# A change to a kernel

A Trainium2 kernel in raw Bass. Each change is traced through the code before it is run; then its result is given, and at the end why.

## The inputs

From the reference program:

~~~python
kernel_name = 'mk_gnn_preln_d4_gnn_r16_d17e28'
~~~

The reference program's inputs, by name, type and shape:

~~~text
x: float32 [6250, 128]
src: int32 [200000]
dst: int32 [200000]
edge_type_8: int32 [200000]
node_type_4: int32 [6250]
L0_gnn_W_k: float32 [4, 128, 128]
L0_gnn_W_q: float32 [4, 128, 128]
L0_gnn_W_v: float32 [4, 128, 128]
L0_gnn_W_pre: float32 [4, 128, 128]
L0_gnn_W_a: float32 [4, 128, 128]
L0_gnn_rel_att: float32 [4, 8, 32, 32]
L0_gnn_rel_msg: float32 [4, 8, 32, 32]
L0_gnn_rel_pri: float32 [4, 8]
L0_gnn_skip: float32 [4]
L1_gnn_ln1_g: float32 [128]
L1_gnn_ln1_b: float32 [128]
L1_gnn_W: float32 [128, 128]
L1_gnn_att_src: float32 [4, 32]
L1_gnn_att_dst: float32 [4, 32]
L1_gnn_gat_b: float32 [128]
L1_gnn_ln2_g: float32 [128]
L1_gnn_ln2_b: float32 [128]
L1_gnn_w1: float32 [128, 256]
L1_gnn_b1: float32 [256]
L1_gnn_w2: float32 [256, 128]
L1_gnn_b2: float32 [128]
L2_gnn_weight: float32 [128, 128]
L2_gnn_bias: float32 [128]
L3_gnn_Wq: float32 [128, 128]
L3_gnn_Wk: float32 [128, 128]
L3_gnn_Wv: float32 [128, 128]
L3_gnn_Wo: float32 [128, 128]
L3_gnn_bo: float32 [128]
L3_gnn_W1: float32 [256, 128]
L3_gnn_b1: float32 [256]
L3_gnn_W2: float32 [128, 256]
L3_gnn_b2: float32 [128]
L3_gnn_bn1_w: float32 [128]
L3_gnn_bn1_b: float32 [128]
L3_gnn_bn2_w: float32 [128]
L3_gnn_bn2_b: float32 [128]
~~~

## The kernel

This version passes the check below. Parts that the changes do not touch are left out, as marked.

~~~python
from contextlib import ExitStack, contextmanager
import numpy as np
import concourse.bass as bass
from concourse import mybir
ALU = mybir.AluOpType
ACT = mybir.ActivationFunctionType
AX = mybir.AxisListType
F32 = mybir.dt.float32
BF16 = mybir.dt.bfloat16
I32 = mybir.dt.int32
P = 128
N = 6250
NT = -(-N // P)
NP = NT * P
TAIL = N - (NT - 1) * P
E = 200000
G = 4
GE = G * P
NG = -(-E // GE)
NV = -(-(NG + NT - 1) // G) * G
VC = 4
VP = NV // VC
# ... lines 23 to 29 stand in the diff
def bcast(ap, shape):
    return ap.unsqueeze(len(ap.shape)).broadcast_to(shape)
class Phase:
    def __init__(self, nc, name, ctx):
        self.nc, self.name, self.ctx, self.sems = nc, name, ctx, []
    def sb(self, name, shape, dt=F32):
        return self.ctx.enter_context(self.nc.sbuf_tensor(f"{self.name}_{name}", shape, dt))
    def ps(self, name, shape, dt=F32):
        return self.ctx.enter_context(self.nc.psum_tensor(f"{self.name}_{name}", shape, dt))
    def sem(self, name):
        self.sems.append(self.nc.alloc_semaphore(f"{self.name}_{name}"))
        return self.sems[-1]
# ... lines 42 to 50 left out
        self.eng, self.sem, self.n = eng, sem, 0
# ... lines 52 to 62 left out
def known(t, least):
    return not isinstance(t, int) or t >= least
class LayerNorm:
# ... lines 66 to 70 left out
    def vector(self, nc, dve):
        link = Chain(dve, self.steps)
# ... lines 73 to 83 left out
        last = nc.vector.tensor_tensor(self.out, self.out, bcast(self.rstd[:], shape), ALU.mult)
        if self.gamma is not None:
# ... lines 86 to 88 left out
            last = nc.vector.tensor_tensor(self.out, self.out, self.beta.unsqueeze(1).broadcast_to(rows), ALU.add)
# ... lines 90 to 95 left out
def plan_visits(nc, c, edge, dram, res):
    with phase(nc, "plan") as p:
        ends_i, ends_b, ends_f = p.sb("ends_i", [1, 2, NG], I32), p.sb("ends_b", [1, 2, NG], I32), p.sb("ends_f", [1, 2, NG])
# ... lines 99 to 104 left out
        dst_g, src_g, et_g = (p.sb(n, [VP, VC, GE], I32) for n in ("dst_g", "src_g", "et_g"))
        dl = p.sb("dl", [VP, GE])
        sq, hi, lo = (p.sb(n, [VP, GE], I32) for n in ("sq", "hi", "lo"))
        feat = p.sb("feat", [VP, 2, 5, GE], BF16)
        last, ia, ib = (p.sb(n, [VP, 2, GE]) for n in ("last", "ia", "ib"))
        flag = p.sb("flag", [VP, 2, GE], BF16)
        ps_first, ps_last = p.ps("ps_first", [P, 512]), p.ps("ps_last", [P, 512])
# ... lines 112 to 117 stand in the diff
        made, stored, turned, taken = (p.sem(n) for n in ("made", "stored", "turned", "taken"))
        block_row_in = p.sem("block_row_in")
        with nc.Block() as block:
            @block.sync
            def _(sp):
                sp.dma_start(ends_i[:], edge["ends"].rearrange("(o k) g -> o k g", o=1)).then_inc(loaded, 16)
# ... lines 124 to 127 left out
                with nc.allow_non_contiguous_dma(reason="a few hundred block numbers, once"):
                    sp.dma_start(dram["blocks"].rearrange("(c p) -> p c", c=VC), bvi[:]).then_inc(idx_stored, 16)
                sp.wait_ge(idx_stored, 16)
                sp.dma_start(res["blocks"][:], dram["blocks"].rearrange("(o v) -> o v", o=1)).then_inc(block_row_in, 16)
                for k in range(VC):
                    sp.wait_ge(made, k + 1)
                    sp.dma_start(dram["feat"][k * VP:(k + 1) * VP], feat[:, k % 2]).then_inc(stored, 16)
# ... lines 135 to 140 stand in the diff
                for k in range(VC):
                    for out, tab in ((dst_g, "dst"), (src_g, "src"), (et_g, "et")):
                        pool.indirect_dma_start(out[:, k, :], None, edge[tab],
                                                bass.IndirectOffsetOnAxis(ap=tvi[:, k:k + 1], axis=0)).then_inc(gathered[k], 16)
            @block.tensor
            def _(pe):
# ... lines 147 to 149 left out
                for k in range(VC):
# ... lines 151 to 153 left out
                    for ps, rows in zip(ps_t, (ia, ib, last)):
                        for g in range(G):
                            mm = nc.tensor.transpose(ps[:, g, :], rows[:, k % 2, g * P:(g + 1) * P], c["ident"][0:VP, 0:VP])
                    mm.then_inc(turned, 1)
            @block.vector
            def _(dve):
# ... lines 160 to 177 left out
                for k in range(VC):
                    link(nc.vector.tensor_scalar(junk[0:VP], csum[0:VP], vis[:, k:k + 1], 0.0, ALU.is_le, ALU.add,
                                                 accum_out=tv[:, k:k + 1]))
                    link(nc.vector.scalar_tensor_tensor(junk[0:VP], git[0:VP], tv[:, k:k + 1], base[0:VP],
                                                        ALU.is_equal, ALU.mult, accum_out=bv[:, k:k + 1]))
                link(nc.vector.tensor_tensor(bv[:], bv[:], vis[:], ALU.add))
                link(nc.vector.tensor_scalar(bv[:], bv[:], float(NT - 1), 0.0, ALU.min, ALU.max))
                link(nc.vector.tensor_scalar(shift[:], bv[:], -float(P), None, ALU.mult))
                link(nc.vector.tensor_copy(tvi[:], tv[:]))
                nc.vector.tensor_copy(bvi[:], bv[:]).then_inc(plan_ready, 1)
                dve.wait_ge(plan_ready, 1)
# ... lines 189 to 195 stand in the diff
                    s = k % 2
                    dve.wait_ge(gathered[k], 48)
                    if k >= 2:
                        dve.wait_ge(stored, 32 * (k - 1))
                    link(nc.vector.tensor_scalar(dl[:], dst_g[:, k, :], shift[:, k:k + 1], -1.0, ALU.add, ALU.max))
                    link(nc.vector.tensor_scalar(dl[:], dl[:], float(P), None, ALU.min))
                    link(nc.vector.tensor_tensor(sq[:], dl[:], dl[:], ALU.mult))
# ... lines 203 to 216 left out
def edge_pass(nc, name, c, dram, res, table, idx, width, heads, dot, softmax, acc, q=None, hist=None):
    hd = D // heads if heads else D
    hw = hd + 1
    aw = heads * hw if heads else D + 1
    weighted = heads > 0
    RING = 8
    SLOTS = 4
    with phase(nc, name) as p:
        rows = p.sb("rows", [P, RING, G, width])
# ... lines 226 to 239 stand in the diff
        drop, fade = p.sb("drop", [P, 2, 4]), p.sb("fade", [P, 2, 4])
        wv = p.sb("wv", [P, 2, G, aw])
        lo_hot, hi_hot = p.sb("lo_hot", [P, 2, G, P], BF16), p.sb("hi_hot", [P, 2, G, NT], BF16)
        ps_pick, ps_pick_t = p.ps("ps_pick", [P, GE]), p.ps("ps_pick_t", [P, GE])
        if dot:
            ps_q = [p.ps("ps_q0", [P, GE]), p.ps("ps_q1", [P, GE])]
        else:
            ps_hist = p.ps("ps_hist", [P, 512])
            ps_q = [p.ps("ps_q", [P, 512])] * 2
        ps_turn, ps_back = p.ps("ps_turn", [4, GE]), p.ps("ps_back", [P, 2, 256])
        ps_top, ps_sum = p.ps("ps_top", [P, 512]), p.ps("ps_sum", [P, 512])
        idx_in = [p.sem(f"idx_in{k}") for k in range(RING)]
        feat_in = [p.sem(f"feat_in{k}") for k in range(SLOTS)]
        seg_in = [p.sem(f"seg_in{k}") for k in range(SLOTS)]
# ... lines 254 to 264 stand in the diff
            with eng.Fori(1, NV // RING - 1) as it:
                for k in range(RING):
                    body(it * RING + k, k, it)
            for i in range(NV - RING, NV + 3):
                body(i, i % RING, i // RING)
        def at(i, k, it, d):
            if isinstance(i, int):
                if not 0 <= i + d < NV:
# ... lines 273 to 277 left out
        def block_of(eng, u):
            return eng.value_load(res["blocks"][0:1, bass.ds(u, 1)], min_val=0, max_val=NT - 1)
        wv4 = wv[:].rearrange("p s g (h w) -> p s g h w", w=hw) if weighted else None
        with nc.Block() as block:
            @block.sync
            def _(sp):
                def body(i, k, it):
                    if (v := at(i, k, it, 0)) is None:
                        return
                    u, s, t, s4, t4 = v
                    if known(u, RING):
                        sp.wait_ge(rows_in[s], t * 64)
                    sp.dma_start(idx_r[:, s, :], idx[:, bass.ds(u, 1), :].rearrange("p v g -> p (v g)")).then_inc(idx_in[s], 16)
                    if known(u, SLOTS):
                        sp.wait_ge(squares, u - (SLOTS - 1))
                    sp.dma_start(feat_r[:, s4, :], dram["feat"][bass.ds(u, 1)].rearrange("v f e -> (v f) e")).then_inc(feat_in[s4], 16)
                    if softmax:
                        if known(u, SLOTS):
# ... lines 296 to 302 stand in the diff
                nc.gpsimd.memset(turns[:], 0.0).then_inc(one, 1)
                pool.wait_ge(one, 1)
                def body(i, k, it):
                    if (v := at(i, k, it, 0)) is None:
# ... lines 307 to 309 left out
                    if known(u, RING):
                        pool.wait_ge(wv_done if weighted else sum_done, u - (RING - 1))
                    if known(u, 1):
                        pool.wait_ge(gate, u)
                    nc.gpsimd.tensor_tensor(turns[:, 0:1], turns[:, 1:2], turns[:, 1:2], ALU.add).then_inc(gate, 1)
                    for g in range(G):
                        pool.indirect_dma_start(rows[:, s, g, :], None, table,
                                                bass.IndirectOffsetOnAxis(ap=idx_r[:, s, g:g + 1], axis=0)).then_inc(rows_in[s], 16)
# ... lines 318 to 323 stand in the diff
                                     skip_group_check=True).then_inc(hist_done, 1)
                def squares_and_back(new, old):
                    if old:
                        u = old[0]
                        pe.wait_ge(run_done, u + 1)
                        if known(u, 1):
                            pe.wait_ge(marked_done, u)
                    if new:
                        u, s, t, s4, t4 = new
# ... lines 333 to 340 stand in the diff
                            mm = nc.tensor.matmul(ps_pick[:, g * P:(g + 1) * P], feat_r[:, s4, g * P:(g + 1) * P],
                                                  c["col_feat"], start=True, stop=True)
                        mm.then_inc(squares, 1)
                    if old:
                        for g in range(G):
                            mm = nc.tensor.transpose(ps_back[:, 0, g * 4:(g + 1) * 4], run[:, g * P:(g + 1) * P], c["ident"][0:4, 0:4])
# ... lines 347 to 363 stand in the diff
                    for g in range(G):
                        mm = nc.tensor.matmul(ps_q[s % 2][:, g * qw:(g + 1) * qw], pick_t[:, s4, g * P:(g + 1) * P],
                                              q[:, bass.ds(b * qw, qw)], start=True, stop=True)
                    mm.then_inc(q_done, 1)
                def turn_logits(v):
                    u, s, t, s4, t4 = v
                    pe.wait_ge(logit_done, u + 1)
                    if known(u, 1):
                        pe.wait_ge(run_done, u)
                    for g in range(G):
                        mm = nc.tensor.transpose(ps_turn[:, g * P:(g + 1) * P], logit[:, s % 2, g * 4:(g + 1) * 4], c["ident"])
                    mm.then_inc(turn_done, 1)
                def sum_rows(v):
                    u, s, t, s4, t4 = v
                    if weighted:
                        pe.wait_ge(wv_done, u + 1)
                    else:
                        pe.wait_ge(rows_in[s], t * 64 + 64)
                        pe.wait_ge(pick_done, u + 1)
                    if known(u, 1):
                        pe.wait_ge(acc_done, u)
                    for g in range(G):
                        rhs = wv[:, s % 2, g, :] if weighted else rows[:, s, g, :]
                        mm = nc.tensor.matmul(ps_sum[:, 0:aw], pick[:, s4, g * P:(g + 1) * P], rhs, start=g == 0, stop=g == G - 1)
                    mm.then_inc(sum_done, 1)
                def block_max(v):
                    u, s, t, s4, t4 = v
# ... lines 391 to 399 stand in the diff
                    pe.wait_ge(hot_done, u + 2)
                    for g in range(G):
                        mm = nc.tensor.matmul(ps_hist[:, 0:NT], lo_hot[:, s % 2, g, :], hi_hot[:, s % 2, g, :],
                                              start=False, stop=False, skip_group_check=True)
                    mm.then_inc(hist_done, 1)
                def body(i, k, it):
                    after, now, before, earlier = (at(i, k, it, d) for d in (1, 0, -1, -2))
                    squares_and_back(after, before if softmax else None)
                    if softmax and earlier:
                        spread_max(earlier)
                    if hist is not None and before:
                        count_sources(before)
                    if weighted and after:
# ... lines 413 to 422 stand in the diff
                def body(i, k, it):
                    if v := at(i, k, it, 1):
                        u, s, t, s4, t4 = v
                        act.wait_ge(squares, u + 1)
                        if known(u, SLOTS):
                            act.wait_ge(sum_done, u - (SLOTS - 1))
# ... lines 429 to 434 stand in the diff
                            act.wait_ge(drop_done, u + 1)
                            if known(u, 2):
                                act.wait_ge(acc_done, u - 1)
                            nc.scalar.activation(fade[:, s % 2, :], drop[:, s % 2, :], ACT.Exp).then_inc(fade_done, 1)
                        act.wait_ge(gap_done, u + 1)
                        if known(u, 2):
                            act.wait_ge(sum_done, u - 1)
                        nc.scalar.activation(wv4[:, s % 2, :, :, hd], gap[:].rearrange("p (g h) -> p g h", g=G), ACT.Exp).then_inc(weight_done, 1)
# ... lines 443 to 448 stand in the diff
                def running_max(v):
                    u, s, t, s4, t4 = v
# ... lines 451 to 462 stand in the diff
                    dve.wait_ge(q_done, u + 1)
                    if known(u, 1):
                        dve.wait_ge(logit_done, u)
                    if dot:
# ... lines 467 to 475 stand in the diff
                    if known(u, 2):
                        dve.wait_ge(gap_done, u - 1)
# ... lines 478 to 519 stand in the diff
                    dve.wait_ge(sum_done, u + 1)
                    nc.vector.tensor_tensor(blk, blk, ps_sum[:, 0:aw], ALU.add).then_inc(acc_done, 1)
                def weigh(v):
                    u, s, t, s4, t4 = v
                    dve.wait_ge(weight_done, u + 1)
                    w = s % 2
                    vals = (rows[:, s, :, D:2 * D].rearrange("p g (h d) -> p g h d", d=hd) if dot
                            else rows[:, s].rearrange("p g (h w) -> p g h w", w=hw)[:, :, :, 0:hd])
                    nc.vector.tensor_tensor(wv4[:, w, :, :, 0:hd], vals, bcast(wv4[:, w, :, :, hd], [P, G, heads, hd]),
                                            ALU.mult).then_inc(wv_done, 1)
                def digits(v):
                    u, s, t, s4, t4 = v
                    if known(u, 2):
                        dve.wait_ge(hist_done, u)
                    elif u == 0:
                        dve.wait_ge(hist_done, 1)
                    for g in range(G):
                        nc.vector.tensor_scalar(lo_hot[:, s % 2, g, :], c["iota_bf"][:, 0:P], res["src_lo"][:, bass.ds(u * G + g, 1)],
                                                None, ALU.is_equal)
                        ins = nc.vector.tensor_scalar(hi_hot[:, s % 2, g, :], c["iota_bf"][:, 0:NT],
                                                      res["src_hi"][:, bass.ds(u * G + g, 1)], None, ALU.is_equal)
# ... lines 541 to 564 stand in the diff
                    nc.vector.tensor_copy(hist, ps_hist[:, 0:NT]).then_inc(one, 1)
class TurnedRows:
    def __init__(self, p, nc, c, x, typed=None, tag=""):
        self.nc, self.c, self.x, self.typed = nc, c, x, typed
        self.n = T if typed is not None else 1
        self.staged_rows = p.sb(tag + "staged_rows", [P, 2, self.n, D])
        self.rows = p.sb(tag + "turned_rows", [P, 2, self.n, P])
        self.ps = p.ps(tag + "ps_turned", [P, self.n, P])
# ... lines 573 to 585 left out
    def turn(self, pe, t, s):
# ... lines 587 to 589 left out
        for y in range(self.n):
            mm = self.nc.tensor.transpose(self.ps[:, y, :], self.staged_rows[:, s, y, :], self.c["ident"])
# ... lines 592 to 622 left out
        loaded, zeroed, scaled, rel_in, steps, kv_made, kv_copied, rel_made, rel_k, rel_v, q_taken, pre_taken = (
            p.sem(n) for n in ("loaded", "zeroed", "scaled", "rel_in", "steps", "kv_made", "kv_copied", "rel_made",
                               "rel_k", "rel_v", "q_taken", "pre_taken"))
        stored = [p.sem("stored0"), p.sem("stored1")]
# ... lines 627 to 717 left out
def typed_output(nc, c, w, x, h, typed, acc, mix, dram):
    with phase(nc, "l0post") as p:
# ... lines 720 to 726 left out
        acc4 = acc.rearrange("p (t h w) -> p t h w", h=4, w=33)
        with nc.Block() as block:
# ... lines 729 to 743 left out
            def _(pe):
                def body(t, s, turn):
# ... lines 746 to 749 left out
                    for y in range(T):
                        mm = nc.tensor.matmul(ps_out[:, s, 0:D], tr.rows[:, s, y, :], wa[:, y, :], start=y == 0, stop=y == T - 1)
# ... lines 752 to 754 left out
            def _(dve):
# ... lines 756 to 774 left out
                def body(t, s, turn):
                    dve.wait_ge(tr.made, t + 1)
                    nc.vector.scalar_tensor_tensor(tile(x, t), ps_out[:, s, 0:D], alpha[:, bass.ds(t, 1)], tile(x, t),
                                                   ALU.mult, ALU.add).then_inc(done, 1)
                node_tiles(dve, body)
def gat_tables(nc, c, w, g, acc, top, ad, dram):
    with phase(nc, "l1pre") as p:
# ... lines 782 to 787 stand in the diff
        acc4 = acc.rearrange("p (t h w) -> p t h w", h=4, w=33)
        with nc.Block() as block:
            @block.sync
            def _(sp):
# ... lines 792 to 794 left out
                sp.wait_ge(table_ready, 1)
                sp.dma_start(dram["gat"].rearrange("(t p) f -> p t f", p=P), acc.rearrange("p (t f) -> p t f", t=NT)).then_inc(table_out, 16)
                sp.wait_ge(table_out, 16)
# ... lines 798 to 803 stand in the diff
            @block.tensor
            def _(pe):
                pe.wait_ge(loaded, 48)
                def body(t, s, turn):
                    tr.turn(pe, t, s)
                    pe.wait_ge(tr.copied, t + 1)
                    if known(t, 2):
# ... lines 811 to 814 left out
            def _(dve):
                link = Chain(dve, steps)
                def body(t, s, turn):
                    dve.wait_ge(tr.made, t + 1)
                    nc.vector.tensor_scalar(acc[:, bass.ds(t * 132, 132)].rearrange("p (h w) -> p h w", w=33)[:, :, 0:32],
                                            ps_out[:, s, 0:D].rearrange("p (h f) -> p h f", f=32), 1.0, None, ALU.mult).then_inc(done, 1)
                node_tiles(dve, body)
# ... lines 822 to 838 stand in the diff
        loaded, steps = p.sem("loaded"), p.sem("steps")
        acc4 = acc.rearrange("p (t h w) -> p t h w", h=4, w=33)
        with nc.Block() as block:
            @block.sync
            def _(sp):
                sp.dma_start(bias[:], row_of(w["L1_gnn_gat_b"])).then_inc(loaded, 16)
# ... lines 845 to 853 left out
def feed_forward(nc, name, c, w1, b1, w2, b2, func, x, into):
    with phase(nc, name) as p:
# ... lines 856 to 861 left out
        with nc.Block() as block:
# ... lines 863 to 872 left out
            def _(pe):
                pe.wait_ge(loaded, 64)
                def body(t, s, turn):
# ... lines 876 to 879 left out
                    for j in range(2):
                        mm = nc.tensor.matmul(ps_hid[:, j, 0:P], w1s[:, j * D:(j + 1) * D], tr.rows[:, s, 0, :], start=True, stop=True)
# ... lines 882 to 885 left out
                    for j in range(2):
                        mm = nc.tensor.matmul(ps_out[:, s, 0:D], hidden[:, s, j, :], w2s[:, j, :], start=j == 0, stop=j == 1)
# ... lines 888 to 912 left out
        steps, clipped, rooted, ready, stored = (p.sem(n) for n in ("steps", "clipped", "rooted", "ready", "stored"))
# ... lines 914 to 933 left out
        wt, bias, deg = p.sb("wt", [P, D]), p.sb("bias", [P, D]), p.sb("deg", [P, NT])
# ... lines 935 to 978 left out
        kv = p.sb("kv", [P, 2, 2 * D])
# ... lines 980 to 982 left out
        stored = [p.sem("stored0"), p.sem("stored1")]
# ... lines 984 to 1025 left out
        wt, bias = p.sb("wt", [P, D]), p.sb("bias", [P, D])
# ... lines 1027 to 1029 left out
        acc4 = acc.rearrange("p (t h w) -> p t h w", h=8, w=17)
# ... lines 1031 to 1066 left out
def batch_norm(nc, name, c, weight, bias, x, square, add_to=None):
    with phase(nc, name) as p:
        wr, br, mean, scale = (p.sb(n, [P, D]) for n in ("wr", "br", "mean", "scale"))
# ... lines 1070 to 1075 left out
        with nc.Block() as block:
# ... lines 1077 to 1097 left out
            def _(dve):
# ... lines 1099 to 1107 left out
                link(nc.vector.tensor_tensor(scale[:], scale[:], wr[:], ALU.mult))
                link(nc.vector.tensor_tensor(x, x, rows(scale[:]), ALU.mult))
                link(nc.vector.tensor_tensor(x, x, rows(br[:]), ALU.add))
                if add_to is not None:
                    link(nc.vector.tensor_tensor(add_to, add_to, x, ALU.add))
def graph_layers(nc, w, consts, out):
# ... lines 1114 to 1119 stand in the diff
        "gat": nc.dram_tensor("gat_rows", (NP, 132), F32).ap(),
        "conv": nc.dram_tensor("conv_rows", (NP, D + 1), F32).ap(),
        "kv": nc.dram_tensor("kv_rows", (NT, P, 2 * D), F32).ap(),
    }
    with ExitStack() as ctx:
# ... lines 1125 to 1139 stand in the diff
             "visit_ids": consts["visit_ids"], "group_ids": consts["group_ids"]}
        with phase(nc, "load") as p:
            loaded, steps = p.sem("loaded"), p.sem("steps")
            with nc.Block() as block:
                @block.sync
                def _(sp):
                    sp.dma_start(x[:], w["x"]).then_inc(loaded, 16)
                    sp.dma_start(kinds[:], w["node_type_4"]).then_inc(loaded, 16)
                    sp.dma_start(ident[:], consts["ident"]).then_inc(loaded, 16)
# ... lines 1149 to 1165 left out
        sums = sb("sums", [P, NT * 136])
        square = sums[:, 0:NT * D].rearrange("p (t d) -> p t d", d=D)
        def clear_sums():
            with phase(nc, "clear%d" % len(cleared)) as p:
                cleared.append(1)
                with nc.Block() as block:
                    @block.vector
                    def _(dve):
                        nc.vector.memset(sums[:], 0.0).then_inc(p.sem("zeroed"), 1)
        cleared = []
        norm_phase(nc, "ln0", x[:], h[:], square, relu=True)
# ... lines 1177 to 1189 stand in the diff
        feed_forward(nc, "ffn1", c, w["L1_gnn_w1"], w["L1_gnn_b1"], w["L1_gnn_w2"], w["L1_gnn_b2"], ACT.Gelu, h[:], x[:])
        norm_phase(nc, "ln2", x[:], h[:], square, relu=True)
        conv = sums[:, 0:NT * (D + 1)]
# ... lines 1193 to 1204 stand in the diff
        batch_norm(nc, "bn1", c, w["L3_gnn_bn1_w"], w["L3_gnn_bn1_b"], h[:], square)
        with phase(nc, "copy3") as p:
            with nc.Block() as block:
                @block.vector
                def _(dve):
                    nc.vector.tensor_copy(q[:], h[:]).then_inc(p.sem("copied"), 1)
        feed_forward(nc, "ffn3", c, w["L3_gnn_W1"], w["L3_gnn_b1"], w["L3_gnn_W2"], w["L3_gnn_b2"], ACT.Relu, h[:], q[:])
        batch_norm(nc, "bn2", c, w["L3_gnn_bn2_w"], w["L3_gnn_bn2_b"], q[:], square, add_to=x[:])
        with phase(nc, "store") as p:
            stored = p.sem("stored")
# ... lines 1215 to 1220 left out
def for_rows(nc, name, gamma, beta, x, out, square, add=None):
# ... lines 1222 to 1277 left out
~~~

## The check

Each version is built for the chip and then run in the instruction-level simulator with its race detector on. The run must end, and the outputs must be finite and agree with the reference within bounds. A version can fail by a data race, a semaphore race, a deadlock, NaN or inf, wrong values, a read of memory that it has not written, or a refusal by the build. The simulator fills memory that was never written with NaN and refuses most reads of bytes that still belong to an earlier tile. The race detector takes semaphore waits and drains, with what follows from them, as order. Queue order serves between TensorE's matmuls and transposes, except in the row-tile case below; on another engine it does not order a compute instruction's write after an earlier compute instruction's read, whatever the distance. It also counts as data races, when nothing orders them, two engines on one PSUM bank and 32-partition quadrant, reads included; two matmuls from different row tiles of one tiling mode into one bank and quadrant; and two Pool instructions in which different Q7 cores both read or both write the same 16 partitions, the cores being counted from each operand's start partition. A wait on an engine's compute instruction covers its earlier compute instructions. Most reads of SBUF or PSUM bytes last written under another tensor's name are refused, padding included.

## Change 1, to the kernel above

~~~diff
--- before.py
+++ after.py
@@ -23,7 +23,7 @@
 D = 128
 R = 8
 T = 4
-BIG = 1e30
+BIG = 2.0 ** 100
 LN_EPS = 1e-5
 LAM = 0.3
 SLOPE = 0.2
@@ -112,6 +112,7 @@
         ps_t = [p.ps(n, [P, G, VP]) for n in ("ps_ta", "ps_tb", "ps_tc")]
         lo_i, hi_i, his = p.sb("lo_i", [P, NG * G + G], I32), p.sb("hi_i", [P, NG * G + G], I32), p.sb("his", [P, NG * G + G], I32)
         n_hist = (NG + 1) * G
+        cols = [p.sb("cols_typed", [P, NV, G], I32), p.sb("cols_src", [P, NV, G], I32), p.sb("cols_last", [P, NV, G], BF16)]
         loaded, rows_ready, spread, steps, plan_ready, idx_stored = (
             p.sem(n) for n in ("loaded", "rows_ready", "spread", "steps", "plan_ready", "idx_stored"))
         gathered = [p.sem(f"gathered{k}") for k in range(VC)]
@@ -135,6 +136,10 @@
                     sp.dma_start(dram["flag"][k * VP:(k + 1) * VP], flag[:, k % 2]).then_inc(stored, 16)
                     sp.wait_ge(stored, 32 * (k + 1))
                 sp.wait_ge(block_row_in, 16)
+                sp.wait_ge(taken, VC)
+                for col, name in zip(cols, ("idx_typed", "idx_src", "last")):
+                    sp.dma_start(dram[name], col[:]).then_inc(stored, 16)
+                sp.wait_ge(stored, 32 * VC + 48)
             @block.gpsimd
             def _(pool):
                 pool.wait_ge(plan_ready, 1)
@@ -189,7 +194,7 @@
                 def take(k):
                     dve.wait_ge(turned, k + 1)
                     vs = slice(k * VP, (k + 1) * VP)
-                    for ps, out in zip(ps_t, (res["idx_typed"], res["idx_src"], res["last"])):
+                    for ps, out in zip(ps_t, cols):
                         ins = nc.vector.tensor_copy(out[:, vs, :], ps[:].rearrange("p g v -> p v g"))
                     ins.then_inc(taken, 1)
                 for k in range(VC):
@@ -226,14 +231,18 @@
         idx_r = p.sb("idx_r", [P, RING, G], I32)
         feat_r = p.sb("feat_r", [5, SLOTS, GE], BF16)
         flag_r = p.sb("flag_r", [4, SLOTS, GE], BF16)
-        last_r = p.sb("last_r", [P, SLOTS, G])
+        last_r = p.sb("last_r", [P, SLOTS, G], BF16)
         pick = p.sb("pick", [P, SLOTS, GE])
-        pick_t = p.sb("pick_t", [P, SLOTS, GE])
+        pick_t = p.sb("pick_t", [P, SLOTS, GE], F32 if dot else BF16)
+        pick_b = p.sb("pick_b", [P, SLOTS, GE], BF16) if softmax else None
+        pick_tb = (p.sb("pick_tb", [P, SLOTS, GE], BF16) if dot else pick_t) if softmax else None
         prod = p.sb("prod", [P, GE])
         logit = p.sb("logit", [P, 2, G * max(heads, 1)])
         gap = p.sb("gap", [P, G * max(heads, 1)])
         run = p.sb("run", [4, GE])
-        marked = p.sb("marked", [P, G, 5])
+        ends = p.sb("ends", [P, G, 4])
+        ends_hi, ends_lo = p.sb("ends_hi", [P, G, 5], BF16), p.sb("ends_lo", [P, G, 5], BF16)
+        top_hi, top_lo = p.sb("top_hi", [P, 4], BF16), p.sb("top_lo", [P, 4], BF16)
         absent = p.sb("absent", [P, 1])
         turns = p.sb("turns", [1, 2])
         top = p.sb("top", [P, 4])
@@ -254,11 +263,12 @@
         rows_in = [p.sem(f"rows_in{k}") for k in range(RING)]
         (squares, pick_done, pick_t_done, q_done, prod_done, logit_done, turn_done, run_done, back_done, marked_done,
          top_part, absent_done, top_done, drop_done, ref_done, gap_part, gap_done, weight_done, wv_done, fade_done,
-         sum_done, faded, acc_done, one, hot_done, hist_done, top_kept, gate) = (p.sem(n) for n in (
+         sum_done, faded, acc_done, one, hot_done, hist_done, top_kept, gate, ends_done, ends_high, top_high,
+         top_split, pick_b_done, pick_tb_done, edge_logit, zeroed) = (p.sem(n) for n in (
             "squares", "pick_done", "pick_t_done", "q_done", "prod_done", "logit_done", "turn_done", "run_done",
             "back_done", "marked_done", "top_part", "absent_done", "top_done", "drop_done", "ref_done", "gap_part",
             "gap_done", "weight_done", "wv_done", "fade_done", "sum_done", "faded", "acc_done", "one", "hot_done",
-            "hist_done", "top_kept", "gate"))
+            "hist_done", "top_kept", "gate", "ends_done", "ends_high", "top_high", "top_split", "pick_b_done", "pick_tb_done", "edge_logit", "zeroed"))
         def visits(eng, body, ahead):
             for i in range(-ahead, RING):
                 body(i, i % RING, i // RING)
@@ -296,7 +306,7 @@
                             sp.wait_ge(run_done, u - (SLOTS - 1))
                             sp.wait_ge(marked_done, u - (SLOTS - 1))
                         sp.dma_start(flag_r[:, s4, :], dram["flag"][bass.ds(u, 1), :].broadcast_to([4, GE])).then_inc(seg_in[s4], 16)
-                        sp.dma_start(last_r[:, s4, :], res["last"][:, bass.ds(u, 1), :].rearrange("p v g -> p (v g)")).then_inc(seg_in[s4], 16)
+                        sp.dma_start(last_r[:, s4, :], dram["last"][:, bass.ds(u, 1), :].rearrange("p v g -> p (v g)")).then_inc(seg_in[s4], 16)
                 visits(sp, body, 0)
             @block.gpsimd
             def _(pool):
@@ -318,6 +328,8 @@
                 visits(pool, body, 0)
             @block.tensor
             def _(pe):
+                if softmax:
+                    pe.wait_ge(zeroed, 1)
                 if hist is not None:
                     pe.wait_ge(hot_done, 1)
                     nc.tensor.matmul(ps_hist[:, 0:NT], lo_hot[:, 0, 0, :], hi_hot[:, 0, 0, :], start=True, stop=False,
@@ -333,8 +345,8 @@
                         pe.wait_ge(feat_in[s4], t4 * 16 + 16)
                         if known(u, 1):
                             if weighted:
-                                pe.wait_ge(pick_t_done, u)
-                            pe.wait_ge(pick_done, u)
+                                pe.wait_ge(pick_tb_done if softmax and dot else pick_t_done, u)
+                            pe.wait_ge(pick_b_done if softmax else pick_done, u)
                         if weighted:
                             nc.tensor.matmul(ps_pick_t[:], c["col_feat"], feat_r[:, s4, :], start=True, stop=True)
                         for g in range(G):
@@ -347,17 +359,19 @@
                         mm.then_inc(back_done, 1)
                 def spread_max(v):
                     u, s, t, s4, t4 = v
-                    pe.wait_ge(top_done, u + 1)
+                    pe.wait_ge(top_split, u + 1)
+                    pe.wait_ge(pick_tb_done if dot else pick_t_done, u + 1)
                     if known(u, 1):
                         pe.wait_ge(gap_part, u)
                     for g in range(G):
-                        mm = nc.tensor.matmul(ps_back[:, 1, g * 4:(g + 1) * 4], pick_t[:, s4, g * P:(g + 1) * P], top[:],
-                                              start=True, stop=True)
+                        for part in (top_hi, top_lo):
+                            mm = nc.tensor.matmul(ps_back[:, 1, g * 4:(g + 1) * 4], pick_tb[:, s4, g * P:(g + 1) * P], part[:],
+                                                  start=part is top_hi, stop=part is top_lo)
                     mm.then_inc(ref_done, 1)
                 def spread_q(v):
                     u, s, t, s4, t4 = v
                     b = block_of(pe, u)
-                    qw = D if dot else 4
+                    qw = D if dot else 12
                     pe.wait_ge(pick_t_done, u + 1)
                     if known(u, 2 if dot else 1):
                         pe.wait_ge(prod_done, u - 1 if dot else u)
@@ -391,9 +405,11 @@
                     pe.wait_ge(marked_done, u + 1)
                     if known(u, 1):
                         pe.wait_ge(top_done, u)
+                    pe.wait_ge(pick_b_done, u + 1)
                     for g in range(G):
-                        mm = nc.tensor.matmul(ps_top[:, 0:5], pick[:, s4, g * P:(g + 1) * P], marked[:, g, :],
-                                              start=g == 0, stop=g == G - 1)
+                        for part in (ends_hi, ends_lo):
+                            mm = nc.tensor.matmul(ps_top[:, 0:5], pick_b[:, s4, g * P:(g + 1) * P], part[:, g, :],
+                                                  start=g == 0 and part is ends_hi, stop=g == G - 1 and part is ends_lo)
                     mm.then_inc(top_part, 1)
                 def count_sources(v):
                     u, s, t, s4, t4 = v
@@ -413,10 +429,10 @@
                         spread_q(after)
                     if softmax and now:
                         turn_logits(now)
+                    if softmax and before:
+                        block_max(before)
                     if earlier:
                         sum_rows(earlier)
-                    if softmax and before:
-                        block_max(before)
                 visits(pe, body, 1)
             @block.scalar
             def _(act):
@@ -429,6 +445,10 @@
                         if weighted:
                             nc.scalar.activation(pick_t[:, s4, :], ps_pick_t[:], ACT.Relu, bias=1.0, scale=-1.0).then_inc(pick_t_done, 1)
                         nc.scalar.activation(pick[:, s4, :], ps_pick[:], ACT.Relu, bias=1.0, scale=-1.0).then_inc(pick_done, 1)
+                        if softmax and dot:
+                            nc.scalar.activation(pick_tb[:, s4, :], ps_pick_t[:], ACT.Relu, bias=1.0, scale=-1.0).then_inc(pick_tb_done, 1)
+                        if softmax:
+                            nc.scalar.activation(pick_b[:, s4, :], ps_pick[:], ACT.Relu, bias=1.0, scale=-1.0).then_inc(pick_b_done, 1)
                     if weighted and (v := at(i, k, it, -2)):
                         u, s, t, s4, t4 = v
                         if softmax:
@@ -443,6 +463,8 @@
                 visits(act, body, 1)
             @block.vector
             def _(dve):
+                if softmax:
+                    nc.vector.memset(ends_lo[:, :, 4], 0.0).then_inc(zeroed, 1)
                 if hist is not None:
                     nc.vector.memset(lo_hot[:, 0, 0, :], 0.0)
                     nc.vector.memset(hi_hot[:, 0, 0, :], 0.0).then_inc(hot_done, 1)
@@ -451,12 +473,20 @@
                     dve.wait_ge(seg_in[s4], t4 * 32 + 32)
                     dve.wait_ge(turn_done, u + 1)
                     nc.vector.tensor_tensor_scan(run[:], flag_r[:, s4, :], ps_turn[:], -BIG, ALU.add, ALU.max).then_inc(run_done, 1)
-                def mark_last(v):
+                def ends_a(v):
                     u, s, t, s4, t4 = v
                     dve.wait_ge(back_done, u + 1)
-                    nc.vector.tensor_tensor(marked[:, :, 0:4], ps_back[:, 0, 0:4 * G].rearrange("p (g h) -> p g h", g=G),
-                                            bcast(last_r[:, s4, :], [P, G, 4]), ALU.mult)
-                    nc.vector.tensor_copy(marked[:, :, 4], last_r[:, s4, :]).then_inc(marked_done, 1)
+                    nc.vector.tensor_tensor(ends[:], ps_back[:, 0, 0:4 * G].rearrange("p (g h) -> p g h", g=G),
+                                            bcast(last_r[:, s4, :], [P, G, 4]), ALU.mult).then_inc(ends_done, 1)
+                def ends_b(v):
+                    u, s, t, s4, t4 = v
+                    dve.wait_ge(ends_done, u + 1)
+                    nc.vector.tensor_copy(ends_hi[:, :, 0:4], ends[:]).then_inc(ends_high, 1)
+                def ends_c(v):
+                    u, s, t, s4, t4 = v
+                    dve.wait_ge(ends_high, u + 1)
+                    nc.vector.tensor_copy(ends_hi[:, :, 4], last_r[:, s4, :])
+                    nc.vector.tensor_tensor(ends_lo[:, :, 0:4], ends[:], ends_hi[:, :, 0:4], ALU.subtract).then_inc(marked_done, 1)
                 def logits_a(v):
                     u, s, t, s4, t4 = v
                     dve.wait_ge(rows_in[s], t * 64 + 64)
@@ -467,9 +497,15 @@
                         nc.vector.tensor_tensor(prod[:].rearrange("p (g d) -> p g d", g=G), rows[:, s, :, 0:D],
                                                 ps_q[s % 2][:].rearrange("p (g d) -> p g d", g=G), ALU.mult).then_inc(prod_done, 1)
                     else:
-                        nc.vector.tensor_tensor(prod[:, 0:4 * G].rearrange("p (g h) -> p g h", g=G),
+                        nc.vector.reduce_sum(prod[:, 0:4 * G].rearrange("p (g h) -> p g h", g=G),
+                                             ps_q[0][:, 0:12 * G].rearrange("p (g k h) -> p g h k", g=G, k=3), AX.X).then_inc(prod_done, 1)
+                def logits_a2(v):
+                    u, s, t, s4, t4 = v
+                    if not dot:
+                        dve.wait_ge(prod_done, u + 1)
+                        nc.vector.tensor_tensor(prod[:, 4 * G:8 * G].rearrange("p (g h) -> p g h", g=G),
                                                 rows[:, s].rearrange("p g (h w) -> p g h w", w=hw)[:, :, :, hd],
-                                                ps_q[0][:, 0:4 * G].rearrange("p (g h) -> p g h", g=G), ALU.add).then_inc(prod_done, 1)
+                                                prod[:, 0:4 * G].rearrange("p (g h) -> p g h", g=G), ALU.add).then_inc(edge_logit, 1)
                 def logits_b(v):
                     u, s, t, s4, t4 = v
                     dve.wait_ge(prod_done, u + 1)
@@ -478,42 +514,57 @@
                     if dot:
                         nc.vector.reduce_sum(logit[:, s % 2, :], prod[:].rearrange("p (k d) -> p k d", d=hd), AX.X).then_inc(logit_done, 1)
                     else:
-                        nc.vector.scalar_tensor_tensor(logit[:, s % 2, :], prod[:, 0:4 * G], SLOPE, prod[:, 0:4 * G],
+                        dve.wait_ge(edge_logit, u + 1)
+                        nc.vector.scalar_tensor_tensor(logit[:, s % 2, :], prod[:, 4 * G:8 * G], SLOPE, prod[:, 4 * G:8 * G],
                                                        ALU.mult, ALU.max).then_inc(logit_done, 1)
-                def raise_max(v):
-                    u, s, t, s4, t4 = v
-                    b = block_of(dve, u)
-                    kept = res["top"][:, bass.ds(b * 4, 4)]
+                def raise_a(v):
+                    u, s, t, s4, t4 = v
                     dve.wait_ge(top_part, u + 1)
                     nc.vector.tensor_scalar(absent[:], ps_top[:, 4:5], BIG, -BIG, ALU.mult, ALU.add).then_inc(absent_done, 1)
+                def raise_b(v):
+                    u, s, t, s4, t4 = v
+                    kept = res["top"][:, bass.ds(block_of(dve, u) * 4, 4)]
                     dve.wait_ge(absent_done, u + 1)
                     if known(u, 1):
                         dve.wait_ge(top_kept, u)
                     nc.vector.scalar_tensor_tensor(top[:], ps_top[:, 0:4], absent[:, 0:1], kept, ALU.add, ALU.max).then_inc(top_done, 1)
+                    return kept
+                def raise_c(v, kept):
+                    u, s, t, s4, t4 = v
                     dve.wait_ge(top_done, u + 1)
+                    nc.vector.tensor_copy(top_hi[:], top[:]).then_inc(top_high, 1)
                     nc.vector.tensor_tensor(drop[:, s % 2, :], kept, top[:], ALU.subtract).then_inc(drop_done, 1)
+                def raise_d(v, kept):
+                    u, s, t, s4, t4 = v
+                    dve.wait_ge(top_high, u + 1)
+                    nc.vector.tensor_tensor(top_lo[:], top[:], top_hi[:], ALU.subtract).then_inc(top_split, 1)
                     dve.wait_ge(drop_done, u + 1)
                     nc.vector.tensor_scalar(kept, top[:], 1.0, None, ALU.mult).then_inc(top_kept, 1)
-                def gaps(v):
+                def gap_a(v):
+                    u, s, t, s4, t4 = v
+                    dve.wait_ge(ref_done, u + 1)
+                    nc.vector.tensor_tensor(gap[:], logit[:, s % 2, :], ps_back[:, 1, 0:4 * G], ALU.subtract).then_inc(gap_part, 1)
+                def gap_b(v):
                     u, s, t, s4, t4 = v
                     if softmax:
-                        dve.wait_ge(ref_done, u + 1)
-                        nc.vector.tensor_tensor(gap[:], logit[:, s % 2, :], ps_back[:, 1, 0:4 * G], ALU.subtract).then_inc(gap_part, 1)
                         dve.wait_ge(gap_part, u + 1)
-                        nc.vector.tensor_scalar(gap[:], gap[:], 0.0, None, ALU.min).then_inc(gap_done, 1)
+                        nc.vector.tensor_scalar(gap[:], gap[:], 60.0, None, ALU.min).then_inc(gap_done, 1)
                     else:
                         dve.wait_ge(logit_done, u + 1)
                         nc.vector.tensor_scalar(gap[:], logit[:, s % 2, :], -5.0, 5.0, ALU.max, ALU.min).then_inc(gap_done, 1)
-                def add_sums(v):
-                    u, s, t, s4, t4 = v
-                    b = block_of(dve, u)
-                    blk = acc[:, bass.ds(b * aw, aw)]
+                def fade_sums(v):
+                    u, s, t, s4, t4 = v
+                    blk = acc[:, bass.ds(block_of(dve, u) * aw, aw)]
                     if softmax:
                         dve.wait_ge(fade_done, u + 1)
                         if known(u, 1):
                             dve.wait_ge(acc_done, u)
                         nc.vector.tensor_tensor(blk.rearrange("p (h w) -> p h w", w=hw), blk.rearrange("p (h w) -> p h w", w=hw),
                                                 bcast(fade[:, s % 2, :], [P, heads, hw]), ALU.mult).then_inc(faded, 1)
+                    return blk
+                def add_sums(v, blk):
+                    u, s, t, s4, t4 = v
+                    if softmax:
                         dve.wait_ge(faded, u + 1)
                     elif known(u, 1):
                         dve.wait_ge(acc_done, u)
@@ -541,24 +592,43 @@
                     ins.then_inc(hot_done, 1)
                 def body(i, k, it):
                     now, before, earlier, oldest = (at(i, k, it, d) for d in (0, -1, -2, -3))
+                    kept = blk = None
                     if softmax and before:
                         running_max(before)
                     if softmax and earlier:
-                        raise_max(earlier)
+                        raise_a(earlier)
                     if hist is not None and now:
                         digits(now)
                     if weighted and now:
                         logits_a(now)
-                    if weighted and earlier:
-                        gaps(earlier)
+                    if softmax and earlier:
+                        kept = raise_b(earlier)
                     if weighted and now:
+                        logits_a2(now)
+                    if softmax and before:
+                        ends_a(before)
+                    if softmax and earlier:
+                        raise_c(earlier, kept)
+                    if weighted and now and dot:
+                        logits_b(now)
+                    if softmax and earlier:
+                        raise_d(earlier, kept)
+                    if weighted and now and not dot:
                         logits_b(now)
                     if oldest:
-                        add_sums(oldest)
+                        blk = fade_sums(oldest)
+                    if softmax and before:
+                        ends_b(before)
+                    if oldest:
+                        add_sums(oldest, blk)
+                    if softmax and earlier:
+                        gap_a(earlier)
+                    if softmax and before:
+                        ends_c(before)
+                    if weighted and earlier:
+                        gap_b(earlier)
                     if weighted and earlier:
                         weigh(earlier)
-                    if softmax and before:
-                        mark_last(before)
                 visits(dve, body, 0)
                 if hist is not None:
                     dve.wait_ge(hist_done, NV + 1)
@@ -782,6 +852,9 @@
         wt = p.sb("wt", [P, D])
         att = p.sb("att", [P, 2, D])
         part = p.sb("part", [P, NT, D])
+        a_sum, a_self, t_hi = p.sb("a_sum", [P, NT, 4]), p.sb("a_self", [P, NT, 4]), p.sb("t_hi", [P, NT, 4], BF16)
+        t_lo = p.sb("t_lo", [P, NT, 4], BF16)
+        self_gap, self_exp = p.sem("self_gap"), p.sem("self_exp")
         tr = TurnedRows(p, nc, c, g)
         ps_out = p.ps("ps_out", [P, 2, 512])
         loaded, steps, done, table_ready, table_out = (p.sem(n) for n in ("loaded", "steps", "done", "table_ready", "table_out"))
@@ -798,6 +871,8 @@
             @block.scalar
             def _(act):
                 node_tiles(act, lambda t, s, turn: tr.copy(act, t, s))
+                act.wait_ge(self_gap, 1)
+                nc.scalar.activation(a_self[:], a_self[:], ACT.Exp).then_inc(self_exp, 1)
             @block.gpsimd
             def _(pool):
                 node_tiles(pool, lambda t, s, turn: tr.stage(pool, t, s))
@@ -822,17 +897,29 @@
                 dve.wait_ge(done, NT)
                 dve.wait_ge(loaded, 48)
                 rows4 = part[:].rearrange("p t (h f) -> p t h f", f=32)
-                for i, out in ((0, acc4[:, :, :, 32]), (1, ad.rearrange("p (t h) -> p t h", h=4))):
+                for i, out in ((0, acc4[:, :, :, 32]), (1, a_sum[:])):
                     for hh in range(4):
                         ins = nc.vector.tensor_tensor(rows4[:, :, hh, :], acc4[:, :, hh, 0:32],
                                                       att[:, i, 32 * hh:32 * hh + 32].unsqueeze(1).broadcast_to([P, NT, 32]), ALU.mult)
                     link(ins)
                     link(nc.vector.reduce_sum(out, rows4, AX.X))
                 top3 = top.rearrange("p (t h) -> p t h", h=4)
-                link(nc.vector.tensor_tensor(top3, acc4[:, :, :, 32], ad.rearrange("p (t h) -> p t h", h=4), ALU.add))
-                nc.vector.scalar_tensor_tensor(top, top, SLOPE, top, ALU.mult, ALU.max).then_inc(table_ready, 1)
+                link(nc.vector.tensor_tensor(a_self[:], acc4[:, :, :, 32], a_sum[:], ALU.add))
+                nc.vector.scalar_tensor_tensor(a_self[:], a_self[:], SLOPE, a_self[:], ALU.mult, ALU.max).then_inc(table_ready, 1)
+                ad4 = ad.rearrange("p (t k h) -> p t k h", k=3, h=4)
+                for k in range(3):
+                    link(nc.vector.tensor_copy(ad4[:, :, k, :], a_sum[:]))
+                    if k < 2:
+                        link(nc.vector.tensor_tensor(a_sum[:], a_sum[:], ad4[:, :, k, :], ALU.subtract))
+                dve.wait_ge(table_ready, 1)
+                link(nc.vector.tensor_copy(t_hi[:], a_self[:]))
+                link(nc.vector.tensor_tensor(t_lo[:], a_self[:], t_hi[:], ALU.subtract))
+                link(nc.vector.tensor_tensor(top3, t_hi[:], t_lo[:], ALU.add))
+                nc.vector.tensor_tensor(a_self[:], a_self[:], top3, ALU.subtract).then_inc(self_gap, 1)
                 dve.wait_ge(table_out, 16)
-                link(nc.vector.memset(acc4[:, :, :, 32], 1.0))
+                dve.wait_ge(self_exp, 1)
+                link(nc.vector.tensor_copy(acc4[:, :, :, 32], a_self[:]))
+                link(nc.vector.tensor_tensor(acc4[:, :, :, 0:32], acc4[:, :, :, 0:32], bcast(a_self[:], [P, NT, 4, 32]), ALU.mult))
 def gat_output(nc, c, w, h, acc, g):
     with phase(nc, "l1post") as p:
         bias = p.sb("bias", [P, D])
@@ -1114,6 +1201,9 @@
     dram = {
         "blocks": nc.dram_tensor("visit_blocks", (NV,), I32).ap(),
         "feat": nc.dram_tensor("visit_features", (NV, 5, GE), BF16).ap(),
+        "idx_typed": nc.dram_tensor("visit_typed_sources", (P, NV, G), I32).ap(),
+        "idx_src": nc.dram_tensor("visit_sources", (P, NV, G), I32).ap(),
+        "last": nc.dram_tensor("visit_segment_ends", (P, NV, G), BF16).ap(),
         "flag": nc.dram_tensor("visit_flags", (NV, GE), BF16).ap(),
         "kv_typed": nc.dram_tensor("kv_typed", (NT, P, R * 2 * D), F32).ap(),
         "pre": nc.dram_tensor("pre_rows", (P, NT, D), F32).ap(),
@@ -1125,15 +1215,14 @@
         def sb(name, shape, dt=F32):
             return ctx.enter_context(nc.sbuf_tensor(name, shape, dt))
         x = sb("x", [P, NT, D])
-        top, a_dst, out_deg = sb("top", [P, NT * 4]), sb("a_dst", [P, NT * 4]), sb("out_deg", [P, NT])
+        top, out_deg = sb("top", [P, NT * 4]), sb("out_deg", [P, NT])
+        a_dst = sb("a_dst", [P, NT * 12], BF16)
         typed, kinds = sb("typed", [P, NT, T]), sb("kinds", [P, NT], I32)
         ident, ones, ones_last = sb("ident", [P, P]), sb("ones", [P, P]), sb("ones_last", [P, P])
         col_f, col_feat = sb("col_f", [5, P]), sb("col_feat", [5, P], BF16)
         iota_f, iota_bf = sb("iota_f", [P, P]), sb("iota_bf", [P, P], BF16)
         res = {
             "blocks": sb("block_row", [1, NV], I32), "top": top,
-            "idx_typed": sb("idx_typed", [P, NV, G], I32), "idx_src": sb("idx_src", [P, NV, G], I32),
-            "last": sb("last_cols", [P, NV, G]),
             "src_lo": sb("src_lo", [P, NV * G], BF16), "src_hi": sb("src_hi", [P, NV * G], BF16),
         }
         c = {"ident": ident[:], "col_feat": col_feat[:], "iota_bf": iota_bf[:], "ones": ones[:], "ones_last": ones_last[:],
@@ -1177,13 +1266,13 @@
         typed_tables(nc, c, w, h[:], typed[:], q[:], dram)
         clear_sums()
         q2 = q[:].rearrange("p t d -> p (t d)")
-        edge_pass(nc, "edges0", c, dram, res, dram["kv_typed"].rearrange("t p (r f) -> (t p r) f", r=R), res["idx_typed"][:],
+        edge_pass(nc, "edges0", c, dram, res, dram["kv_typed"].rearrange("t p (r f) -> (t p r) f", r=R), dram["idx_typed"],
                   2 * D, 4, True, True, sums[:, 0:NT * 132], q=q2)
         typed_output(nc, c, w, x[:], h[:], typed[:], sums[:, 0:NT * 132], q[:], dram)
         norm_phase(nc, "ln1", x[:], h[:], square, relu=True)
         for_rows(nc, "ln1g", w["L1_gnn_ln1_g"], w["L1_gnn_ln1_b"], h[:], q[:], square)
         gat_tables(nc, c, w, q[:], sums[:, 0:NT * 132], top[:], a_dst[:], dram)
-        edge_pass(nc, "edges1", c, dram, res, dram["gat"], res["idx_src"][:], 132, 4, False, True, sums[:, 0:NT * 132],
+        edge_pass(nc, "edges1", c, dram, res, dram["gat"], dram["idx_src"], 132, 4, False, True, sums[:, 0:NT * 132],
                   q=a_dst[:], hist=out_deg[:])
         gat_output(nc, c, w, h[:], sums[:, 0:NT * 132], q[:])
         for_rows(nc, "ln2g", w["L1_gnn_ln2_g"], w["L1_gnn_ln2_b"], q[:], h[:], square, add=x[:])
@@ -1193,12 +1282,12 @@
         conv3 = conv.rearrange("p (t f) -> p t f", t=NT)
         conv_table(nc, h[:], out_deg[:], conv3, dram)
         clear_sums()
-        edge_pass(nc, "edges2", c, dram, res, dram["conv"], res["idx_src"][:], D + 1, 0, False, False, conv)
+        edge_pass(nc, "edges2", c, dram, res, dram["conv"], dram["idx_src"], D + 1, 0, False, False, conv)
         conv_output(nc, c, w, x[:], conv3, q[:])
         norm_phase(nc, "ln3", x[:], h[:], square, relu=True)
         attention_tables(nc, c, w, h[:], q[:], dram)
         clear_sums()
-        edge_pass(nc, "edges3", c, dram, res, dram["kv"].rearrange("t p f -> (t p) f"), res["idx_src"][:], 2 * D, 8, True, False,
+        edge_pass(nc, "edges3", c, dram, res, dram["kv"].rearrange("t p f -> (t p) f"), dram["idx_src"], 2 * D, 8, True, False,
                   sums[:], q=q2)
         hn = square
         attention_output(nc, c, w, h[:], sums[:], q[:], h[:])
~~~

### Trace

1. The hunks, in order.
- BIG becomes 2**100.
- plan: `cols` (two I32, one BF16, [P, 440, 4]); `take` writes them; SP stores them to DRAM on `stored`.
- edge_pass tensors: `last_r` BF16; `pick_t` F32 or BF16; new `pick_b`, `pick_tb`, `ends`, `ends_hi/lo`, `top_hi/lo`; eight new semaphores.
- SP loads `last_r` from DRAM; PE waits `zeroed`, then `pick_b_done`/`pick_tb_done`; `spread_max` and `block_max` use hi/lo pairs; qw is 12 without dot; `block_max` moves ahead of `sum_rows`.
- ACT writes `pick_tb` and `pick_b`.
- DVE: `mark_last`, `raise_max`, `gaps` and `add_sums` are split and reordered in `body`.
- gat_tables: `a_sum`, `a_self`, `t_hi`, `t_lo`, an Exp, a three-part BF16 `ad`.
- graph_layers: three DRAM tables, `a_dst` [P, NT*12] BF16, three resident tensors dropped, callers pass DRAM indices.

2. BIG. 2**100 is exact in bf16, so -BIG splits into hi = -2**100 and lo = 0, and `BIG*1 - BIG` is 0. Nothing overflows.

3. Plan stores. NG = 391, NT = 49, NV = 440, VP = 110. SP first waits `stored` to 32*4 = 128, then `sp.wait_ge(taken, VC)`, issues three DMAs and waits 176. DVE's largest wait on `stored` is 64, met before the three start. Does `taken` reach 4? The calls of `take` are in left-out lines; the passing code must have filled all four column slices through it. Space: `cols` takes 7040+7040+3520 bytes per partition while 21120 bytes of resident tensors disappear.

4. ACT and PE on the pick banks. ACT reads `ps_pick_t` for `pick_t`, then `pick_tb`; it reads `ps_pick` for `pick`, then `pick_b`. PE's next squares wait `pick_tb_done if softmax and dot else pick_t_done` and `pick_b_done if softmax else pick_done`, the last reader of each bank. Slot reuse: ACT waits `sum_done, u - 3`, and PE issues `spread_max(u-4)` and `block_max(u-4)` before `sum_rows(u-4)`, whose completion covers them.

5. `ps_back` is [P, 2, 256] F32, exactly one 2 KiB bank, and the Trainium skill's PSUM page says that two engines on one bank and quadrant collide even at disjoint columns. Can DVE's `ends_a(before)` read half 0 while PE's `spread_max(earlier)` writes half 1? PE waits `top_split, u + 1`, incremented in `raise_d`, which DVE issues after `ends_a`; that wait covers the read. The next transpose waits `marked_done` from `ends_c`, behind `gap_a`. Ordered.

6. `spread_max` accumulates hi with start=True, then lo at once into the same four columns. A later g's start clears bits of finished columns only, so no sum is lost. `block_max` starts once for eight matmuls. `ends_lo` column 4 is zeroed by DVE before `zeroed`, which PE awaits.

7. DVE body, run by hand for edges0 (dot, softmax). The new order at visit i is running_max(i-1), raise_a(i-2), logits_a(i), raise_b(i-2), ends_a(i-1), raise_c(i-2), logits_b(i), raise_d(i-2), fade_sums(i-3), ends_b(i-1), add_sums(i-3), gap_a(i-2), ends_c(i-1), gap_b(i-2), weigh(i-2).
The old order put `gaps(earlier)` before `logits_b(now)`. What did `logits_b` rely on there? Its text holds `dve.wait_ge(prod_done, u + 1)`, then the unchanged lines `if known(u, 2):` and `dve.wait_ge(gap_done, u - 1)`, guarding `logit[:, s % 2, :]` against the read of visit u-2.

8. Values. `gap_done` gains one per visit, only at the end of `gap_b` (either branch). After visit e it is e+1.
- Body 0: u = 0, known(0, 2) is false, no wait. earlier is None, no gap_b. gap_done = 0.
- Body 1: u = 1, no wait. earlier is visit -1, None. gap_done = 0.
- Body 2: u = 2, known is true, so logits_b(2) waits gap_done >= 1. That increment is gap_b(0), with earlier = 0, in this same body 2, after raise_d, fade_sums, ends_b and gap_a. gap_done is still 0.
The waiting engine is the one that must issue gap_b(0). DVE's queue is in order, so it halts at this wait.

9. Can another engine increment `gap_done`? ACT only waits it (`act.wait_ge(gap_done, u + 1)`); PE, Pool and SP print no increment. Could the shift be off by one, with u-1 meaning visit u-3? Reaching u-1 = 1 needs the first increment, visit 0 = u-2, so it is truly the same body's gap. Under the old order gaps(0) came just before logits_b(2) and the wait passed.
Stopped with DVE: raise_d(0), so `top_split` stays 0 and PE waits in spread_max(0) after its squares; ACT waits `gap_done, 1`. Nothing else feeds DVE.

10. Both branches of the new body have it: the dot call is before raise_d, the other one before fade_sums, and gap_b follows both. In edges3 (softmax False) gap_b needs only `logit_done`, but still follows logits_b. A steady visit, u = 100, would wait gap_done >= 99 with 98 reached.

11. Rest, briefly. gat_tables: `table_ready`, `self_gap` and `self_exp` order `a_self` across DVE and ACT, and acc is rewritten only after `table_out`. The 12-wide `ps_q` layout g*12 + k*4 + h matches the reduce view. Edges outside the visited block give at most exp(60), multiplied by a zero pick, so they remain finite.

12. Weighing. The arithmetic, the shared `ps_back` bank and the new buffers close. The one fault is the move of logits_b ahead of gap_b while `dve.wait_ge(gap_done, u - 1)` stays: a wait on the same engine's later instruction, met at visit 2 of the first edge pass on every schedule. No earlier phase shows a fault. The forecast is a hang, with DVE stuck on `gap_done`.

Verdict before the run: it deadlocks (chance of passing: 3 in 100).

### Result

The version deadlocked.

~~~text
DeadlockException: Deadlock detected!
simulate(): machine quiescent with 15 timeline(s) still parked — deadlock:
  Core 0: DVE waits for an instruction of its own.
  The program has branches, so an instruction said to be still to come may never run.
  Core 0: DVE is stuck at I-3834 (TensorReduce, kernel.py:515): edges0_gap_done (Sem140) is 0 and must be >= 1. DVE I-3847 (TensorSca
~~~

## Trying a fix

Step 8 found it: I-3834 is `logits_b(2)`'s reduce, `edges0_gap_done` 0 against 1 is its wait, and I-3847, where the message is cut, is likely `gap_b(0)`. As step 7's guarded read also comes later, `logit` needs more slots; all its users take `s4`.

~~~diff
--- before.py
+++ after.py
@@ -238,5 +238,5 @@
         pick_tb = (p.sb("pick_tb", [P, SLOTS, GE], BF16) if dot else pick_t) if softmax else None
         prod = p.sb("prod", [P, GE])
-        logit = p.sb("logit", [P, 2, G * max(heads, 1)])
+        logit = p.sb("logit", [P, SLOTS, G * max(heads, 1)])
         gap = p.sb("gap", [P, G * max(heads, 1)])
         run = p.sb("run", [4, GE])
@@ -386,5 +386,5 @@
                         pe.wait_ge(run_done, u)
                     for g in range(G):
-                        mm = nc.tensor.transpose(ps_turn[:, g * P:(g + 1) * P], logit[:, s % 2, g * 4:(g + 1) * 4], c["ident"])
+                        mm = nc.tensor.transpose(ps_turn[:, g * P:(g + 1) * P], logit[:, s4, g * 4:(g + 1) * 4], c["ident"])
                     mm.then_inc(turn_done, 1)
                 def sum_rows(v):
@@ -510,11 +510,11 @@
                     u, s, t, s4, t4 = v
                     dve.wait_ge(prod_done, u + 1)
-                    if known(u, 2):
-                        dve.wait_ge(gap_done, u - 1)
+                    if known(u, 3):
+                        dve.wait_ge(gap_done, u - 2)
                     if dot:
-                        nc.vector.reduce_sum(logit[:, s % 2, :], prod[:].rearrange("p (k d) -> p k d", d=hd), AX.X).then_inc(logit_done, 1)
+                        nc.vector.reduce_sum(logit[:, s4, :], prod[:].rearrange("p (k d) -> p k d", d=hd), AX.X).then_inc(logit_done, 1)
                     else:
                         dve.wait_ge(edge_logit, u + 1)
-                        nc.vector.scalar_tensor_tensor(logit[:, s % 2, :], prod[:, 4 * G:8 * G], SLOPE, prod[:, 4 * G:8 * G],
+                        nc.vector.scalar_tensor_tensor(logit[:, s4, :], prod[:, 4 * G:8 * G], SLOPE, prod[:, 4 * G:8 * G],
                                                        ALU.mult, ALU.max).then_inc(logit_done, 1)
                 def raise_a(v):
@@ -544,5 +544,5 @@
                     u, s, t, s4, t4 = v
                     dve.wait_ge(ref_done, u + 1)
-                    nc.vector.tensor_tensor(gap[:], logit[:, s % 2, :], ps_back[:, 1, 0:4 * G], ALU.subtract).then_inc(gap_part, 1)
+                    nc.vector.tensor_tensor(gap[:], logit[:, s4, :], ps_back[:, 1, 0:4 * G], ALU.subtract).then_inc(gap_part, 1)
                 def gap_b(v):
                     u, s, t, s4, t4 = v
@@ -552,5 +552,5 @@
                     else:
                         dve.wait_ge(logit_done, u + 1)
-                        nc.vector.tensor_scalar(gap[:], logit[:, s % 2, :], -5.0, 5.0, ALU.max, ALU.min).then_inc(gap_done, 1)
+                        nc.vector.tensor_scalar(gap[:], logit[:, s4, :], -5.0, 5.0, ALU.max, ALU.min).then_inc(gap_done, 1)
                 def fade_sums(v):
                     u, s, t, s4, t4 = v
~~~

At visit u the wait asks for u - 2, which `gap_b(u-3)` reached in the previous body. With four slots the overwritten logits belong to u - 4, already read by DVE and, under softmax, by PE before `ref_done`. The cost is at most 256 bytes per partition, with eight heads. The remaining waits close when followed by hand; the risk is a later race or value fault that the early hang hid. Chance of passing: 83 in 100.

The patched version passed the check.

The run confirms that the hang is gone and that no fault lay behind it in the simulator; the patched version was not run on a chip. The patch cures the fault and keeps the change's order. It gives up at most 256 bytes per partition. Its wait also covers visit u-3, one more than four slots need, though that increment is already issued. That `s4` follows the visit modulo `SLOTS` rests on the left-out lines of `at`.

## Why change 1 failed

An engine cannot pass a wait that only its own later instruction satisfies; this comes from the code and the message. Before the change, `gaps(earlier)` preceded `logits_b(now)`, so the same wait was met and two slots were enough. The Trainium skill's PSUM page calls the VectorE queue strict FIFO, so a chip would hang too (not run).

The trace in hindsight. The verdict was right, and step 8 decided it; step 10's steady case recounts correctly. Step 3 could only infer that the calls of `take` raise `taken` to 4, because their lines are left out; the patched version, which keeps `sp.wait_ge(taken, VC)`, settles that for the simulator, and it bears out the closures on `ps_back`, the pick banks and `gat_tables`. The trace named no second fault, and none showed.

To carry over. When the calls of a software-pipelined body are reordered on one engine, check each wait, whether or not it guards a buffer's reuse, for an increment that now stands later on that same engine or depends on an instruction that does, running by hand the first visit at which the wait takes effect. If the reuse distance has grown, compare it with the number of buffer slots.
